# Recounting PSUM slot releases, whole-slot PSUM reads, and same-engine ordering in the gated cross-attention and FFN kernel

A Trainium2 kernel in raw Bass, reviewed for correctness before it was run.

## The reference

~~~python
import numpy as np
import jax
import jax.numpy as jnp
def _softmax(x, axis=-1):
    return jax.nn.softmax(x, axis=axis)
def _gelu(x):
    return jax.nn.gelu(x, approximate=True)
def _silu(x):
    return jax.nn.silu(x)
def _sigmoid(x):
    return jax.nn.sigmoid(x)
def _layernorm(x, axis=-1, eps=1e-05):
    m = jnp.mean(x, axis=axis, keepdims=True)
    v = jnp.var(x, axis=axis, keepdims=True)
    return (x - m) / jnp.sqrt(v + eps)
def _scatter_add(tgt, idx, src, axis=0):
    return tgt.at[idx].add(src)
def _segment_sum(src, seg, n):
    return jax.ops.segment_sum(src, seg, n)
kernel_name = 'mk_flamingo_gated_d1_seqx_r4_b0d138'
def setup_inputs(seed: int=0):
    np.random.seed(seed)
    _w = jnp.asarray
    def _rec_inputs():
        import jax
        import jax.numpy as jnp
        _rk = jax.random.key(seed)
        x = -0.000125 + 0.9999 * jax.random.normal(jax.random.fold_in(_rk, 1), (2, 512, 1024), jnp.float32)
        _lenS = 512 - jax.random.randint(jax.random.fold_in(_rk, 7), (2,), 0, max(1, 512 // 4) + 1, jnp.int32)
        _lenS2 = 1024 - jax.random.randint(jax.random.fold_in(_rk, 8), (2,), 0, max(1, 1024 // 4) + 1, jnp.int32)
        _ctx_4096P = jax.random.normal(jax.random.fold_in(_rk, 11), (2, 16, 1024), jnp.float32)
        _ctx_4096c = jax.random.dirichlet(jax.random.fold_in(_rk, 511), 0.3 * jnp.ones((16,), jnp.float32), (2, 1024))
        _ctx_4096t = jnp.einsum('bsk,bkd->bsd', _ctx_4096c, _ctx_4096P)
        _ctx_4096t = _ctx_4096t * jax.lax.rsqrt(jnp.mean(jnp.square(_ctx_4096t)) + 1e-12) * 0.953939
        ctx_4096 = -5.72187e-05 + 0.999849 * (_ctx_4096t + 0.3 * jax.random.normal(jax.random.fold_in(_rk, 611), (2, 1024, 1024), jnp.float32))
        _g = jax.random.normal(jax.random.fold_in(_rk, 9001), (2, 1), jnp.float32)
        _g = jnp.sign(_g) * jnp.maximum(jnp.abs(_g), 1.0) + (_g == 0) * 1.0
        g_xattn = _g[0]
        g_ffn = _g[1]
        return (x, ctx_4096, g_xattn, g_ffn)
    x, ctx_4096, g_xattn, g_ffn = _rec_inputs()
    def _L0_xattn_setup():
        import jax, jax.numpy as jnp
        import numpy as np
        QMIN = 0.0
        QMAX = 255.0
        def fake_quant(x, scale, zp):
            s = scale.reshape(())
            z = zp.reshape(())
            q = jnp.clip(jnp.round(x / s + z), QMIN, QMAX)
            return (q - z) * s
        key = jax.random.key(seed)
        k1, k2 = jax.random.split(key)
        B, M, K, N = (4, 512, 1024, 1024)
        x1 = jax.random.normal(k1, (B, M, K), dtype=jnp.float32)
        x2 = jax.random.normal(k2, (B, K, N), dtype=jnp.float32)
        x1_scale = jnp.full((1,), 8.0 / 255.0, dtype=jnp.float32)
        x1_zp = jnp.full((1,), 128.0, dtype=jnp.float32)
        x2_scale = jnp.full((1,), 8.0 / 255.0, dtype=jnp.float32)
        x2_zp = jnp.full((1,), 128.0, dtype=jnp.float32)
        return {'x1': x1, 'x2': x2, 'x1_scale': x1_scale, 'x1_zp': x1_zp, 'x2_scale': x2_scale, 'x2_zp': x2_zp}
    _L0_xattn_all = _L0_xattn_setup()
    _L0_xattn_in = {k: v for k, v in _L0_xattn_all.items() if k in ('x1_scale', 'x1_zp', 'x2_scale', 'x2_zp')}
    del _L0_xattn_all
    def _L0_ffn_setup():
        import jax, jax.numpy as jnp
        import numpy as np
        H, FF = (1024, 3584)
        B, S = (4, 512)
        key = jax.random.key(seed)
        ks = jax.random.split(key, 7)
        x = jax.random.normal(ks[0], (B, S, H), dtype=jnp.float32)
        gate_t = jax.random.randint(ks[1], (FF, H), -1, 2, dtype=jnp.int32)
        up_t = jax.random.randint(ks[2], (FF, H), -1, 2, dtype=jnp.int32)
        down_t = jax.random.randint(ks[3], (H, FF), -1, 2, dtype=jnp.int32)
        gate_s = jax.random.uniform(ks[4], (FF,), jnp.float32, 0.01, 0.1)
        up_s = jax.random.uniform(ks[5], (FF,), jnp.float32, 0.01, 0.1)
        down_s = jax.random.uniform(ks[6], (H,), jnp.float32, 0.01, 0.1)
        return {'x': x, 'gate_t': gate_t, 'up_t': up_t, 'down_t': down_t, 'gate_s': gate_s, 'up_s': up_s, 'down_s': down_s}
    _L0_ffn_all = _L0_ffn_setup()
    _L0_ffn_in = {k: v for k, v in _L0_ffn_all.items() if k in ('gate_t', 'up_t', 'down_t', 'gate_s', 'up_s', 'down_s')}
    del _L0_ffn_all
    return {'x': x, 'ctx_4096': ctx_4096, 'g_xattn': g_xattn, 'g_ffn': g_ffn, 'L0_xattn_x1_scale': _L0_xattn_in['x1_scale'], 'L0_xattn_x1_zp': _L0_xattn_in['x1_zp'], 'L0_xattn_x2_scale': _L0_xattn_in['x2_scale'], 'L0_xattn_x2_zp': _L0_xattn_in['x2_zp'], 'L0_ffn_gate_t': _L0_ffn_in['gate_t'], 'L0_ffn_up_t': _L0_ffn_in['up_t'], 'L0_ffn_down_t': _L0_ffn_in['down_t'], 'L0_ffn_gate_s': _L0_ffn_in['gate_s'], 'L0_ffn_up_s': _L0_ffn_in['up_s'], 'L0_ffn_down_s': _L0_ffn_in['down_s']}
def reference(x, ctx_4096, g_xattn, g_ffn, L0_xattn_x1_scale, L0_xattn_x1_zp, L0_xattn_x2_scale, L0_xattn_x2_zp, L0_ffn_gate_t, L0_ffn_up_t, L0_ffn_down_t, L0_ffn_gate_s, L0_ffn_up_s, L0_ffn_down_s):
    import jax
    import jax.numpy as jnp
    def _L0_xattn_ref(x1, x2, x1_scale, x1_zp, x2_scale, x2_zp):
        import jax, jax.numpy as jnp
        import numpy as np
        QMIN = 0.0
        QMAX = 255.0
        def fake_quant(x, scale, zp):
            s = scale.reshape(())
            z = zp.reshape(())
            q = jnp.clip(jnp.round(x / s + z), QMIN, QMAX)
            return (q - z) * s
        q1 = fake_quant(x1, x1_scale, x1_zp)
        q2 = fake_quant(x2, x2_scale, x2_zp)
        return jnp.matmul(q1, q2)
    def _L0_ffn_ref(x, gate_t, up_t, down_t, gate_s, up_s, down_s):
        import jax, jax.numpy as jnp
        import numpy as np
        H, FF = (1024, 3584)
        B, S = (4, 512)
        Bb, Ss, Hh = x.shape
        x_flat = x.reshape(Bb * Ss, Hh)
        gate_w = gate_t.astype(jnp.float32) * gate_s[:, None]
        up_w = up_t.astype(jnp.float32) * up_s[:, None]
        down_w = down_t.astype(jnp.float32) * down_s[:, None]
        gate_out = x_flat @ gate_w.T
        up_out = x_flat @ up_w.T
        hidden = jax.nn.silu(gate_out) * up_out
        out_flat = hidden @ down_w.T
        return out_flat.reshape(Bb, Ss, -1)
    x = x + jnp.tanh(g_xattn[0]) * _L0_xattn_ref(_layernorm(x, axis=-1), ctx_4096, L0_xattn_x1_scale, L0_xattn_x1_zp, L0_xattn_x2_scale, L0_xattn_x2_zp)
    x = x + jnp.tanh(g_ffn[0]) * _L0_ffn_ref(_layernorm(x, axis=-1), L0_ffn_gate_t, L0_ffn_up_t, L0_ffn_down_t, L0_ffn_gate_s, L0_ffn_up_s, L0_ffn_down_s)
    return x
_drawn_inputs = setup_inputs
def setup_inputs(seed=0):
    import zlib
    import numpy as np
    out = dict(_drawn_inputs(seed))
    spreads = {}
    factors = {}
    for name, (base, spread) in spreads.items():
        noise = np.random.default_rng([zlib.crc32(name.encode()), seed]).standard_normal(out[name].shape)
        drawn = base * np.exp(spread * noise) if base else spread * noise
        out[name] = jnp.asarray(drawn.astype(out[name].dtype))
    for name, factor in factors.items():
        out[name] = (out[name] * factor).astype(out[name].dtype)
    return out
~~~

## The kernel before

This version failed with a data race:

~~~text
RaceCondition: Single-core race (core 0)
WRITE(down) without proper synchronization with prior op WRITE(down) which is Activation instruction #18, but this WRITE is only synchronized with Activation instructions through #15.
Prior Instruction I-3140 : ACT Activation wait:S[a_ready]>=1 out=[dt.float32@down_set+10240:[[14336, 128], [1, 1024]], dt.float32@rows_set:[[4, 128], [1, 1]]] in=[dt.float16@down_set+16384:[[28672, 128], [1, 1024]], 0, 1, 0] func=ActivationFunctionType.Copy  update:S[rows_ready]++1
Current Instruction I-3142 : ACT Activation wait:S[a_ready]>=2 out=[dt.float32@down_set+10240:[[14336, 128], [1, 1024]], dt.float32@rows_set+1:[[4, 128], [1, 1]]] in=[dt.float16@down_set+17408:[[28672, 128], [1, 1024]], 0, 1, 0] func=ActivationFunctionType.Copy  update:S[rows_ready]++1
~~~

~~~python
from contextlib import ExitStack
import concourse.bass as bass
from concourse import mybir
ALU = mybir.AluOpType
ACT = mybir.ActivationFunctionType
AX = mybir.AxisListType
F32 = mybir.dt.float32
F16 = mybir.dt.float16
I32 = mybir.dt.int32
RMAX = bass.bass_isa.ReduceOp.max
P = 128
HALF = 512
EPS = 1e-5
MAGIC = 1.5 * 2.0 ** 23
QMIN, QMAX, QMID = 0.0, 255.0, 128.0
XSCALE = 1024.0
SEED = float(0x5F3759DF)
def flamingo_block(nc, x, ctx_in, gu_t, down_t, gate_s, up_s, down_s,
                   g_xattn, g_ffn, s1, z1, s2, z2, out):
    B, S, H = x.shape
    FT = gu_t.shape[0]
    KT = H // P
    TT = S // P
    NH = H // HALF
    FX = 16
    U = 4
    assert B == 2 and TT == 4 and NH == 2 and S == HALF and FT % U == 0 and FX == TT * U
    USE_A = [0, 3 + TT + 1 + TT + FX - 1]
    USE_X = [USE_A[0] + 4, USE_A[1] + 4]
    USE_T0 = USE_X[0] + TT
    USE_G0 = USE_T0 + TT
    USE_A[1] = USE_G0 + FX
    USE_X[1] = USE_A[1] + 4
    USE_G0B = USE_X[1] + TT
    USE_D0 = USE_G0B + FT - FX
    USE_G1 = USE_D0 + 2 * TT
    USE_D1 = USE_G1 + FT
    assert all(u % 4 == 0 for u in (USE_A[0], USE_X[0], USE_T0, USE_G0, USE_A[1], USE_X[1],
                                    USE_G0B, USE_D0, USE_G1, USE_D1))
    x_rows = x.rearrange("b (t p) h -> (b t) p h", p=P)
    out_rows = out.rearrange("b (t p) h -> (b t) p h", p=P)
    ctx_rows = ctx_in.rearrange("b (k p) n -> b k p n", p=P)
    with ExitStack() as stack:
        def sb(name, shape, dt):
            return stack.enter_context(nc.sbuf_tensor(name, shape, dt))
        def sem(name):
            return stack.enter_context(nc.semaphore(name))
        ps = stack.enter_context(nc.psum_tensor("ps", [P, 4, 2, HALF], F32))
        ps_all = ps[:, :, :, :].rearrange("p s h n -> p (s h n)")
        ps16 = ps_all.bitcast(F16).rearrange("p (s h n) -> p s h n", s=4, h=2)
        hid = sb("hid", [P, FT, 2, HALF], F16)
        down = sb("down", [P, FT, H], F16)
        ring = sb("ring", [P, 2, 2, KT, P], F16)
        xT = sb("xT", [P, KT, 2, S], F16)
        x1 = sb("x1", [P, B * TT, H], F32)
        gu_stage = sb("gu_stage", [P, 2, 2 * H], I32)
        down_stage = sb("down_stage", [P, H], I32)
        silu = sb("silu", [P, 2, HALF], F32)
        hfull = sb("hfull", [P, 2, HALF], F32)
        down_scale = sb("down_scale", [P, H], F32)
        dtmp = sb("dtmp", [P, 2, HALF], F32)
        hid_tail = hid[:, FX:FT, :, :].rearrange("p f a n -> p (f a n)")
        q_ctx = hid_tail[:, 0:KT * H].rearrange("p (k n) -> p k n", k=KT)
        aT = hid_tail[:, KT * H:KT * H + KT * S].rearrange("p (k n) -> p k n", k=KT)
        down_head = down[:, 0:FX, :].rearrange("p f n -> p (f n)").bitcast(F32)
        ctx0_stage = down_head.rearrange("p (k n) -> p k n", k=KT)
        down_tail = down[:, FX:FT, :].rearrange("p f n -> p (f n)")
        a_q = down_tail[:, 0:TT * H].rearrange("p (t n) -> p t n", t=TT)
        tail32 = down_tail[:, TT * H:].bitcast(F32).rearrange("p (c n) -> p c n", n=H)
        xq_tmp, col_corr = tail32[:, 0, :], tail32[:, 1, :]
        ctx1_stage = tail32[:, 2:4, :]
        xq_tmps0 = [xq_tmp, tail32[:, 2, :], tail32[:, 3, :]]
        cross_tmp = tail32[:, 2, :]
        y_own = silu[:, :, :].rearrange("p a n -> p (a n)")
        hl_own = hfull[:, :, :].rearrange("p a n -> p (a n)").bitcast(F16).rearrange("p (c n) -> p c n", c=2)
        y_spare = ctx0_stage[:, 0, :]
        hl_spare = down[:, 2:4, :]
        ident = sb("ident", [P, P], F16)
        ones = sb("ones", [P, P], F16)
        scal = sb("scal", [P, 6], F32)
        S1, Z1, S2, Z2, GX, GF = (scal[:, j:j + 1] for j in range(6))
        der = sb("der", [P, 16], F32)
        R1, R2, C1, C2, KC, CC, TX, TF, BND, POW, IPW, DSC, MG, MU, NG, NU = (der[:, j:j + 1] for j in range(16))
        mm_in = der[:, 12:14]
        mm_out = sb("mm_out", [P, 2], F32)
        gus = sb("gus", [P, 2, FT], F32)
        gs_eff = sb("gs_eff", [P, FT], F32)
        us_eff = sb("us_eff", [P, FT], F32)
        stats = sb("stats", [P, 2, 6], F32)
        meanvar = sb("meanvar", [P, 2], F32)
        nt = sb("nt", [P, 4], F32)
        ln1 = sb("ln1", [P, TT, 2], F32)
        ln2 = sb("ln2", [P, B * TT, 2], F32)
        rows = sb("rows", [P, TT], F32)
        rowc = sb("rowc", [P, 1], F32)
        consts_in = sem("consts_in")
        down_scale_in = sem("down_scale_in")
        x_in = [sem(f"x_in{t}") for t in range(B * TT)]
        ctx0_in = [sem(f"ctx0_in{k}") for k in range(KT)]
        ctx1_in = [sem(f"ctx1_in{j}") for j in range(2)]
        gu_in = [sem(f"gu_in{j}") for j in range(2)]
        down_in = sem("down_in")
        out_done = sem("out_done")
        pool_step = sem("pool_step")
        ident_ready = sem("ident_ready")
        scale_max = sem("scale_max")
        dve_step = sem("dve_step")
        act_step = sem("act_step")
        consts_ready = sem("consts_ready")
        tanh_ready = sem("tanh_ready")
        maxes_ready = sem("maxes_ready")
        ln1_ready = sem("ln1_ready")
        xq_affine = sem("xq_affine")
        a_ready = sem("a_ready")
        rows_ready = sem("rows_ready")
        ctx_affine = sem("ctx_affine")
        q_ready = sem("q_ready")
        a_turned = sem("a_turned")
        cross_done = sem("cross_done")
        y_ready = sem("y_ready")
        hi_ready = sem("hi_ready")
        lo_ready = sem("lo_ready")
        y_turned = sem("y_turned")
        xT_hi = sem("xT_hi")
        slot_free = sem("slot_free")
        gate_cast = sem("gate_cast")
        up_cast = sem("up_cast")
        down_cast = sem("down_cast")
        gate_done = sem("gate_done")
        up_done = sem("up_done")
        silu_ready = sem("silu_ready")
        hid_hi = sem("hid_hi")
        hid_lo = sem("hid_lo")
        down_done = sem("down_done")
        out_ready = sem("out_ready")
        block = stack.enter_context(nc.Block())
        @block.sync
        def _(sp):
            for src, dst in ((s1, S1), (z1, Z1), (s2, S2), (z2, Z2), (g_xattn, GX), (g_ffn, GF)):
                sp.dma_start(dst, src.partition_broadcast(P)).then_inc(consts_in, 16)
            sp.dma_start(gus[:, 0, :], gate_s).then_inc(consts_in, 16)
            sp.dma_start(gus[:, 1, :], up_s).then_inc(consts_in, 16)
            for t in range(TT):
                sp.dma_start(x1[:, t, :], x_rows[t]).then_inc(x_in[t], 16)
            for k in range(KT):
                sp.dma_start(ctx0_stage[:, k, :], ctx_rows[0, k]).then_inc(ctx0_in[k], 16)
            sp.dma_start(down_scale[:, :], down_s.partition_broadcast(P)).then_inc(down_scale_in, 16)
            for f in range(2):
                sp.dma_start(gu_stage[:, f, :], gu_t[f]).then_inc(gu_in[f], 16)
            for t in range(TT, 2 * TT):
                sp.dma_start(x1[:, t, :], x_rows[t]).then_inc(x_in[t], 16)
            def load_gu(count, f, j):
                sp.wait_ge(gate_cast, count - 1)
                sp.wait_ge(up_cast, count - 1)
                sp.dma_start(gu_stage[:, j % 2, :], gu_t[f]).then_inc(gu_in[j % 2], 16)
            def load_down(f, first=False):
                if not first:
                    sp.wait_ge(down_cast, f)
                sp.dma_start(down_stage[:, :], down_t[f]).then_inc(down_in, 16)
            def turn_a(i, first):
                for j in range(U):
                    if j % 2 == 0:
                        if not first:
                            sp.wait_ge(q_ready, KT + 2 * i + j // 2 - 1)
                        else:
                            sp.wait_ge(y_ready, TT)
                        sp.dma_start(ctx1_stage[:, j // 2, :], ctx_rows[1, 2 * i + j // 2])\
                            .then_inc(ctx1_in[j // 2], 16)
                    load_down(i * U + j, first=first and j == 0)
                    load_gu(i * U + j + 2, i * U + j + 2, j)
            turn_a(0, True)
            with sp.Fori(1, FX // U) as i:
                turn_a(i, False)
            with sp.Fori(FX // U, FT // U - 1) as i:
                for j in range(U):
                    load_down(i * U + j)
                    load_gu(i * U + j + 2, i * U + j + 2, j)
            for j in range(U):
                f = FT - U + j
                load_down(f)
                load_gu(f + 2, (f + 2) % FT, j)
            with sp.Fori(0, FT // U - 1) as i:
                for j in range(U):
                    load_gu(i * U + j + 2 + FT, i * U + j + 2, j)
            for j in range(U - 2):
                f = FT - U + j
                load_gu(f + 2 + FT, f + 2, j)
        @block.gpsimd
        def _(pool):
            nc.gpsimd.memset(ident[:, :], 0.0).then_inc(pool_step, 1)
            nc.gpsimd.memset(ones[:, :], 1.0).then_inc(ident_ready, 1)
            pool.wait_ge(pool_step, 1)
            nc.gpsimd.affine_select(out=ident[:, :], in_=ident[:, :], compare_op=ALU.not_equal, fill=1.0,
                                    base=0, pattern=[[-1, P]], channel_multiplier=1).then_inc(ident_ready, 1)
            pool.wait_ge(maxes_ready, 2)
            nc.gpsimd.partition_all_reduce(mm_out[:, :], mm_in, P, RMAX).then_inc(scale_max, 1)
        @block.tensor
        def _(pe):
            def quantised_transposes(b):
                for t, (use, bank) in enumerate(((0, 0), (0, 1), (1, 0), (2, 0))):
                    use += USE_A[b]
                    pe.wait_ge(a_ready, b * TT + t + 1)
                    if bank == 0 and use >= 4:
                        pe.wait_ge(slot_free, use - 3)
                    for k in range(KT):
                        mm = pe.transpose(ps16[:, use % 4, bank, k * P:(k + 1) * P],
                                          a_q[:, t, k * P:(k + 1) * P], ident[:, :])
                    mm.then_inc(a_turned, 1)
            def cross_k(b, t, k):
                slot = (USE_X[b] + t) % 4
                lhs = ones[:, :] if t < 0 else aT[:, k, t * P:(t + 1) * P]
                for n in range(NH):
                    mm = pe.matmul(ps[:, slot, n, :], lhs, q_ctx[:, k, n * HALF:(n + 1) * HALF],
                                   start=(k == 0), stop=(k == KT - 1))
                if k == KT - 1:
                    mm.then_inc(cross_done, 1)
            def cross(b):
                if b == 1:
                    pe.wait_ge(slot_free, USE_X[b] - 4)
                for k in range(KT):
                    pe.wait_ge(q_ready, b * KT + k + 1)
                    cross_k(b, -1, k)
                    for t in range(TT - 1):
                        if k == 0:
                            pe.wait_ge(slot_free, USE_X[b] + t - 3)
                            if t == 0:
                                pe.wait_ge(slot_free, USE_X[b] - 1)
                        cross_k(b, t, k)
                pe.wait_ge(slot_free, USE_X[b])
                for k in range(KT):
                    cross_k(b, TT - 1, k)
            def y_transposes(b, t, slot, spare, use):
                hl = hl_spare if spare else hl_own
                pe.wait_ge(lo_ready, b * TT + t + 1)
                pe.wait_ge(slot_free, use - 3)
                for part in range(2):
                    for k in range(KT):
                        mm = pe.transpose(ps16[:, slot, part, k * P:(k + 1) * P],
                                          hl[:, part, k * P:(k + 1) * P], ident[:, :])
                mm.then_inc(y_turned, 1)
            def gate_up(count, use, j):
                pe.wait_ge(slot_free, use - 3)
                for g, cast, done in ((0, gate_cast, gate_done), (1, up_cast, up_done)):
                    pe.wait_ge(cast, count + 1)
                    for k in range(KT):
                        for part in range(2):
                            mm = pe.matmul(ps[:, j, g, :], ring[:, j % 2, g, k, :], xT[:, k, part, :],
                                           start=(k == 0 and part == 0),
                                           stop=(k == KT - 1 and part == 1))
                    mm.then_inc(done, 1)
            def down_tile(t, slot, use):
                pe.wait_ge(slot_free, use - 3)
                for f in range(FT):
                    for part in range(2):
                        for n in range(NH):
                            mm = pe.matmul(ps[:, slot, n, :], hid[:, f, part, bass.ts(t, P)],
                                           down[:, f, n * HALF:(n + 1) * HALF],
                                           start=(f == 0 and part == 0),
                                           stop=(f == FT - 1 and part == 1))
                mm.then_inc(down_done, 1)
            pe.wait_ge(ident_ready, 2)
            quantised_transposes(0)
            cross(0)
            for t in range(TT):
                y_transposes(0, t, t, t % 2, USE_T0 + t)
            pe.wait_ge(slot_free, USE_G0)
            pe.wait_ge(xT_hi, TT)
            with pe.Fori(0, FX // U) as i:
                for j in range(U):
                    gate_up(i * U + j, USE_G0 + i * U + j, j)
            quantised_transposes(1)
            cross(1)
            with pe.Fori(FX // U, FT // U) as i:
                for j in range(U):
                    gate_up(i * U + j, USE_G0B - FX + i * U + j, j)
            pe.wait_ge(hid_lo, FT)
            pe.wait_ge(hid_hi, FT)
            pe.wait_ge(down_cast, FT)
            with pe.Fori(0, TT // 2) as i:
                for j in range(2):
                    down_tile(i * 2 + j, 2 * j, USE_D0 + 4 * i + 2 * j)
                    pe.wait_ge(xT_hi, 2 * i + j + TT - 1)
                    y_transposes(1, i * 2 + j, 2 * j + 1, 0, USE_D0 + 4 * i + 2 * j + 1)
            pe.wait_ge(slot_free, USE_G1)
            pe.wait_ge(xT_hi, 2 * TT)
            with pe.Fori(0, FT // U) as i:
                for j in range(U):
                    gate_up(FT + i * U + j, USE_G1 + i * U + j, j)
            pe.wait_ge(hid_lo, 2 * FT)
            pe.wait_ge(hid_hi, 2 * FT)
            with pe.Fori(0, TT // 2) as i:
                for j in range(2):
                    down_tile(i * 2 + j, i * 2 + j,
                              USE_D1 + i * 2 + j)
        @block.scalar
        def _(act):
            def affine(dst, src, scale, bias):
                return nc.scalar.activation(dst, src, ACT.Identity, scale=scale, bias=bias)
            def rows_affine(b, t, tmp, step):
                act.wait_ge(ln1_ready, b * TT + t + 1)
                affine(tmp, x1[:, b * TT + t, :], ln1[:, t, 0:1], ln1[:, t, 1:2]).then_inc(act_step, 1)
                act.wait_ge(act_step, step + 1)
                affine(tmp, tmp, R1, Z1).then_inc(xq_affine, 1)
            def row_sums(b, t, tmp):
                act.wait_ge(a_ready, b * TT + t + 1)
                nc.scalar.activation(tmp, a_q[:, t, :], ACT.Copy,
                                     accum_out=rows[:, t:t + 1] if isinstance(t, int) else rows[:, bass.ds(t, 1)]
                                     ).then_inc(rows_ready, 1)
            def ctx_aff(stage):
                affine(stage, stage, R2, Z2).then_inc(ctx_affine, 1)
            def high_part(n, y, hl):
                act.wait_ge(y_ready, n + 1)
                nc.scalar.copy(hl[:, 0, :], y).then_inc(hi_ready, 1)
            def xT_copy(n, t, slot):
                act.wait_ge(y_turned, n + 1)
                nc.scalar.copy(xT[:, :, 0, bass.ts(t, P)],
                               ps16[:, slot, 0, :].rearrange("p (k m) -> p k m", k=KT)).then_inc(xT_hi, 1)
            def cast_gate(count, j):
                act.wait_ge(gu_in[j % 2], 16 * (count // 2 + 1) if isinstance(count, int)
                            else (count - j % 2) * 8 + 16)
                nc.scalar.copy(ring[:, j % 2, 0, :, :].rearrange("p k m -> p (k m)"),
                               gu_stage[:, j % 2, 0:H]).then_inc(gate_cast, 1)
            def hidden_step(count, f, use, j, cast=True):
                act.wait_ge(gate_done, count + 1)
                act.wait_ge(slot_free, use - 1)
                nc.scalar.activation(silu[:, j % 2, :], ps[:, j, 0, :], ACT.Silu,
                                     scale=gs_eff[:, bass.ds(f, 1)]).then_inc(silu_ready, 1)
                if cast:
                    cast_gate(count + 2, j)
                act.wait_ge(slot_free, use + 1)
                nc.scalar.copy(hid[:, f, 0, :], hfull[:, j % 2, :]).then_inc(hid_hi, 1)
            act.wait_ge(consts_in, 16 * 8)
            nc.scalar.activation(der[:, 6:8], scal[:, 4:6], ACT.Tanh).then_inc(tanh_ready, 1)
            act.wait_ge(consts_ready, 1)
            for t in range(TT):
                if t >= 3:
                    act.wait_ge(a_ready, t - 2)
                rows_affine(0, t, xq_tmps0[t % 3], t)
                for k in (2 * t, 2 * t + 1):
                    act.wait_ge(ctx0_in[k], 16)
                    ctx_aff(ctx0_stage[:, k, :])
            act.wait_ge(a_ready, TT)
            for t in range(TT):
                row_sums(0, t, xq_tmp)
            cast_gate(0, 0)
            cast_gate(1, 1)
            for t in range(TT):
                if t >= 2:
                    act.wait_ge(y_turned, t - 1)
                high_part(t, y_spare if t % 2 else y_own, hl_spare if t % 2 else hl_own)
                if t >= 1:
                    xT_copy(t - 1, t - 1, t - 1)
            xT_copy(TT - 1, TT - 1, TT - 1)
            act.wait_ge(consts_ready, 2)
            with act.Fori(0, FX // U) as i:
                for j in range(U):
                    hidden_step(i * U + j, i * U + j, USE_G0 + i * U + j, j)
                    if j == 1:
                        rows_affine(1, i, xq_tmp, i + TT)
                    if j == 3:
                        row_sums(1, i, xq_tmp)
                    if j in (0, 2):
                        act.wait_ge(ctx1_in[j // 2], (i + 1) * 16)
                        ctx_aff(ctx1_stage[:, j // 2, :])
            with act.Fori(FX // U, FT // U) as i:
                for j in range(U):
                    hidden_step(i * U + j, i * U + j, USE_G0B - FX + i * U + j, j)
            with act.Fori(0, TT // 2) as i:
                for j in range(2):
                    t = i * 2 + j
                    act.wait_ge(y_turned, t + TT)
                    high_part(t + TT, y_own, hl_own)
                    xT_copy(t + TT, t, 2 * j + 1)
                    act.wait_ge(out_ready, t + 1)
                    act.dma_start(out_rows[t], x1[:, t, :]).then_inc(out_done, 16)
            with act.Fori(0, FT // U - 1) as i:
                for j in range(U):
                    hidden_step(FT + i * U + j, i * U + j, USE_G1 + i * U + j, j)
            for j in range(U):
                f = FT - U + j
                hidden_step(FT + f, f, USE_G1 + f, j, cast=j < U - 2)
            with act.Fori(TT, 2 * TT) as t:
                act.wait_ge(out_ready, t + 1)
                act.dma_start(out_rows[t], x1[:, t, :]).then_inc(out_done, 16)
            act.wait_ge(out_done, 16 * 2 * TT)
        @block.vector
        def _(dve):
            chain = [0]
            def link(ins, base=None):
                chain[0] += 1
                ins.then_inc(dve_step, 1)
                dve.wait_ge(dve_step, chain[0] if base is None else base + chain[0])
            V = nc.vector
            def inv_std(rowtile, base=None):
                V.bn_stats(stats[:, 0, :], rowtile[:, 0:HALF])
                link(V.bn_stats(stats[:, 1, :], rowtile[:, HALF:H]), base)
                link(V.bn_aggr(meanvar[:, :], stats[:, :, :].rearrange("p a s -> p (a s)")), base)
                link(V.tensor_scalar(nt[:, 0:1], meanvar[:, 1:2], EPS, None, ALU.add), base)
                V.tensor_scalar(nt[:, 1:2], nt[:, 0:1], -0.5, None, ALU.mult)
                link(V.tensor_scalar(nt[:, 2:3].bitcast(I32), nt[:, 0:1].bitcast(I32), 1, None,
                                     ALU.logical_shift_right), base)
                link(V.tensor_scalar(nt[:, 2:3].bitcast(I32), nt[:, 2:3].bitcast(I32), -1.0, SEED,
                                     ALU.mult, ALU.add), base)
                for _ in range(3):
                    link(V.scalar_tensor_tensor(nt[:, 3:4], nt[:, 2:3], nt[:, 1:2], nt[:, 2:3],
                                                ALU.mult, ALU.mult), base)
                    link(V.scalar_tensor_tensor(nt[:, 2:3], nt[:, 3:4], 1.5, nt[:, 2:3],
                                                ALU.add, ALU.mult), base)
            def first_norm(b, t, base=None):
                inv_std(x1[:, b * TT + t, :], base)
                V.tensor_copy(ln1[:, t, 0:1], nt[:, 2:3])
                V.scalar_tensor_tensor(ln1[:, t, 1:2], meanvar[:, 0:1], -1.0, nt[:, 2:3],
                                       ALU.mult, ALU.mult).then_inc(ln1_ready, 1)
            def quantise(tmp, dst, done, base=None):
                link(V.tensor_scalar(tmp, tmp, QMIN, QMAX, ALU.max, ALU.min), base)
                V.tensor_scalar(dst, tmp, MAGIC, -(MAGIC + QMID), ALU.add, ALU.add).then_inc(done, 1)
            def column_corr(b):
                dve.wait_ge(cross_done, b * (TT + 1) + 1)
                slot = (USE_X[b] - 1) % 4
                V.tensor_scalar(col_corr[:, 0:HALF], ps[:, slot, 0, :], C1, KC, ALU.mult, ALU.add)
                V.tensor_scalar(col_corr[:, HALF:H], ps[:, slot, 1, :], C1, KC, ALU.mult,
                                ALU.add).then_inc(slot_free, 1)
            def residual(b, t):
                T, slot = b * TT + t, (USE_X[b] + t) % 4
                link(V.tensor_scalar(rowc[:, :], rows[:, t:t + 1], C2, None, ALU.mult))
                dve.wait_ge(cross_done, b * (TT + 1) + t + 2)
                dve.wait_ge(slot_free, USE_X[b])
                V.scalar_tensor_tensor(cross_tmp[:, 0:HALF], ps[:, slot, 0, :], rowc[:, :],
                                       col_corr[:, 0:HALF], ALU.add, ALU.add)
                V.scalar_tensor_tensor(cross_tmp[:, HALF:H], ps[:, slot, 1, :], rowc[:, :],
                                       col_corr[:, HALF:H], ALU.add, ALU.add).then_inc(slot_free, 1)
                dve.wait_ge(slot_free, USE_X[b] + t + 1)
                link(V.scalar_tensor_tensor(x1[:, T, :], cross_tmp, CC, x1[:, T, :], ALU.mult, ALU.add))
                inv_std(x1[:, T, :])
                V.tensor_scalar(ln2[:, T, 1:2], nt[:, 2:3], XSCALE, None, ALU.mult)
                link(V.tensor_copy(ln2[:, T, 0:1], meanvar[:, 0:1]))
            def second_norm(n, y):
                if isinstance(n, int):
                    mean, scale = ln2[:, n, 0:1], ln2[:, n, 1:2]
                else:
                    mean, scale = ln2[:, n, 0:1], ln2[:, n, 1:2]
                V.tensor_scalar(y, x1[:, n, :], mean, scale, ALU.subtract, ALU.mult).then_inc(y_ready, 1)
            def low_part(n, y, hl):
                dve.wait_ge(y_ready, n + 1)
                dve.wait_ge(hi_ready, n + 1)
                V.tensor_tensor(hl[:, 1, :], y, hl[:, 0, :], ALU.subtract).then_inc(lo_ready, 1)
            def xT_copy(n, t, slot):
                dve.wait_ge(y_turned, n + 1)
                V.tensor_copy(xT[:, :, 1, bass.ts(t, P)],
                              ps16[:, slot, 1, :].rearrange("p (k m) -> p k m", k=KT)).then_inc(slot_free, 1)
            def aT_copies(b):
                for t, (use, bank) in enumerate(((0, 0), (0, 1), (1, 0), (2, 0))):
                    dve.wait_ge(a_turned, b * TT + t + 1)
                    ins = V.tensor_copy(aT[:, :, t * P:(t + 1) * P],
                                        ps16[:, (USE_A[b] + use) % 4, bank, :].rearrange("p (k m) -> p k m", k=KT))
                    if t > 0:
                        ins.then_inc(slot_free, 1)
            def cast_up(count, j):
                dve.wait_ge(gu_in[j % 2], 16 * (count // 2 + 1) if isinstance(count, int)
                            else (count - j % 2) * 8 + 16)
                V.tensor_copy(ring[:, j % 2, 1, :, :].rearrange("p k m -> p (k m)"),
                              gu_stage[:, j % 2, H:2 * H]).then_inc(up_cast, 1)
            def cast_down(f):
                dve.wait_ge(down_in, f * 16 + 16)
                V.tensor_copy(down[:, f, :], down_stage[:, :]).then_inc(down_cast, 1)
            def hidden_step(count, f, use, j, cast=True):
                dve.wait_ge(up_done, count + 1)
                dve.wait_ge(silu_ready, count + 1)
                V.scalar_tensor_tensor(hfull[:, j % 2, :], ps[:, j, 1, :], us_eff[:, bass.ds(f, 1)],
                                       silu[:, j % 2, :], ALU.mult, ALU.mult).then_inc(slot_free, 1)
                if cast:
                    cast_up(count + 2, j)
                dve.wait_ge(slot_free, use + 1)
                dve.wait_ge(hid_hi, count + 1)
                V.tensor_tensor(hid[:, f, 1, :], hfull[:, j % 2, :], hid[:, f, 0, :],
                                ALU.subtract).then_inc(hid_lo, 1)
            def finish(b, t, slot):
                n = t + b * TT
                dve.wait_ge(down_done, n + 1)
                V.tensor_tensor(dtmp[:, 0, :], ps[:, slot, 0, :], down_scale[:, 0:HALF], ALU.mult)
                V.tensor_tensor(dtmp[:, 1, :], ps[:, slot, 1, :], down_scale[:, HALF:H],
                                ALU.mult).then_inc(slot_free, 1)
                dve.wait_ge(slot_free, (USE_D0 + 2 * t if b == 0 else USE_D1 + t) + 1)
                V.tensor_tensor(x1[:, n, :], dtmp[:, :, :].rearrange("p a n -> p (a n)"), x1[:, n, :],
                                ALU.add).then_inc(out_ready, 1)
            dve.wait_ge(consts_in, 16 * 8)
            V.reciprocal(R1, S1)
            V.reciprocal(R2, S2)
            V.tensor_scalar(C1, Z1, -1.0, QMID, ALU.mult, ALU.add)
            link(V.tensor_scalar(C2, Z2, -1.0, QMID, ALU.mult, ALU.add))
            V.scalar_tensor_tensor(KC, C1, float(H), C2, ALU.mult, ALU.mult)
            dve.wait_ge(tanh_ready, 1)
            link(V.scalar_tensor_tensor(CC, TX, S1, S2, ALU.mult, ALU.mult))
            V.tensor_reduce(MG, gus[:, 0, :], AX.X, ALU.max)
            V.tensor_reduce(MU, gus[:, 1, :], AX.X, ALU.max)
            V.tensor_reduce(NG, gus[:, 0, :], AX.X, ALU.min)
            link(V.tensor_reduce(NU, gus[:, 1, :], AX.X, ALU.min))
            V.scalar_tensor_tensor(MG, NG, -1.0, MG, ALU.mult, ALU.max).then_inc(maxes_ready, 1)
            V.scalar_tensor_tensor(MU, NU, -1.0, MU, ALU.mult, ALU.max).then_inc(maxes_ready, 1)
            V.tensor_scalar(gs_eff[:, :], gus[:, 0, :], 1.0 / XSCALE, None, ALU.mult).then_inc(consts_ready, 1)
            for t in range(TT):
                dve.wait_ge(x_in[t], 16)
                first_norm(0, t)
            for t in range(TT):
                dve.wait_ge(xq_affine, t + 1)
                quantise(xq_tmps0[t % 3], a_q[:, t, :], a_ready)
            aT_copies(0)
            for k in range(KT):
                dve.wait_ge(ctx_affine, k + 1)
                quantise(ctx0_stage[:, k, :], q_ctx[:, k, :], q_ready)
            dve.wait_ge(down_scale_in, 16)
            dve.wait_ge(scale_max, 1)
            link(V.scalar_tensor_tensor(BND, mm_out[:, 0:1], float(H) * H, mm_out[:, 1:2], ALU.mult, ALU.mult))
            link(V.tensor_scalar(BND, BND, 1e-30, None, ALU.max))
            link(V.tensor_scalar(IPW.bitcast(I32), BND.bitcast(I32), 0x7F800000, None, ALU.bitwise_and))
            link(V.reciprocal(POW, IPW))
            V.tensor_scalar(POW, POW, 2.0 ** 14, None, ALU.mult)
            link(V.tensor_scalar(IPW, IPW, 2.0 ** -14, None, ALU.mult))
            V.tensor_scalar(us_eff[:, :], gus[:, 1, :], POW, 1.0 / XSCALE, ALU.mult, ALU.mult)
            link(V.tensor_scalar(DSC, TF, IPW, None, ALU.mult))
            V.tensor_scalar(down_scale[:, :], down_scale[:, :], DSC, None, ALU.mult).then_inc(consts_ready, 1)
            cast_up(0, 0)
            cast_up(1, 1)
            ys, hls = (y_own, y_spare), (hl_own, hl_spare)
            column_corr(0)
            for t in range(TT + 1):
                if t < TT:
                    dve.wait_ge(rows_ready, TT)
                    residual(0, t)
                if t >= 1:
                    low_part(t - 1, ys[(t - 1) % 2], hls[(t - 1) % 2])
                if t < TT:
                    if t >= 2:
                        dve.wait_ge(hi_ready, t - 1)
                        dve.wait_ge(lo_ready, t - 1)
                    second_norm(t, ys[t % 2])
                if t >= 2:
                    xT_copy(t - 2, t - 2, t - 2)
            xT_copy(TT - 1, TT - 1, TT - 1)
            base, chain[0] = chain[0], 0
            PER = 14
            with dve.Fori(0, FX // U) as i:
                for j in range(U):
                    hidden_step(i * U + j, i * U + j, USE_G0 + i * U + j, j)
                    cast_down(i * U + j)
                    if j == 0:
                        for t in range(TT):
                            dve.wait_ge(x_in[TT + t], 16)
                        first_norm(1, i, i * PER + base)
                    if j == 2:
                        dve.wait_ge(xq_affine, i + TT + 1)
                        quantise(xq_tmp, a_q[:, i, :], a_ready, i * PER + base)
                    if j in (1, 3):
                        dve.wait_ge(ctx_affine, 2 * i + KT + j // 2 + 1)
                        quantise(ctx1_stage[:, j // 2, :], q_ctx[:, 2 * i + j // 2, :], q_ready, i * PER + base)
            assert chain[0] == PER, chain[0]
            chain[0] = base + (FX // U) * PER
            aT_copies(1)
            column_corr(1)
            dve.wait_ge(rows_ready, 2 * TT)
            for t in range(TT):
                residual(1, t)
            with dve.Fori(FX // U, FT // U) as i:
                for j in range(U):
                    hidden_step(i * U + j, i * U + j, USE_G0B - FX + i * U + j, j)
                    cast_down(i * U + j)
            with dve.Fori(0, TT // 2) as i:
                for j in range(2):
                    t = i * 2 + j
                    dve.wait_ge(lo_ready, t + TT)
                    dve.wait_ge(hi_ready, t + TT)
                    if j == 0:
                        dve.wait_ge(hid_hi, FT)
                        dve.wait_ge(hid_lo, FT)
                    second_norm(t + TT, y_own)
                    low_part(t + TT, y_own, hl_own)
                    finish(0, t, 2 * j)
                    xT_copy(t + TT, t, 2 * j + 1)
            with dve.Fori(0, FT // U - 1) as i:
                for j in range(U):
                    hidden_step(FT + i * U + j, i * U + j, USE_G1 + i * U + j, j)
            for j in range(U):
                f = FT - U + j
                hidden_step(FT + f, f, USE_G1 + f, j, cast=j < U - 2)
            with dve.Fori(0, TT) as t:
                finish(1, t, t)
def kernel(**inputs):
    import numpy as np
    import concourse.bacc as bacc
    from concourse.bass_utils import run_bass_kernel_spmd
    P = 128
    get = {k: np.asarray(v) for k, v in inputs.items()}
    gate_t, up_t, down_t = (get[f"L0_ffn_{n}_t"] for n in ("gate", "up", "down"))
    FF, H = gate_t.shape
    FT, KT = FF // P, H // P
    def by_tile(w):
        return w.reshape(FT, P, KT, P).transpose(0, 3, 2, 1).reshape(FT, P, 1, KT * P)
    arrays = {
        "x": get["x"],
        "ctx": get["ctx_4096"],
        "gate_up": np.concatenate([by_tile(gate_t), by_tile(up_t)], axis=2).reshape(FT, P, 2 * KT * P),
        "down": down_t.T.reshape(FT, P, H),
        "gate_s": get["L0_ffn_gate_s"].reshape(FT, P).T,
        "up_s": get["L0_ffn_up_s"].reshape(FT, P).T,
        "down_s": get["L0_ffn_down_s"],
        "g_xattn": get["g_xattn"],
        "g_ffn": get["g_ffn"],
        "s1": get["L0_xattn_x1_scale"],
        "z1": get["L0_xattn_x1_zp"],
        "s2": get["L0_xattn_x2_scale"],
        "z2": get["L0_xattn_x2_zp"],
    }
    arrays = {k: np.ascontiguousarray(v) for k, v in arrays.items()}
    nc = bacc.Bacc("TRN2", target_bir_lowering=False, num_devices=1)
    args = [nc.dram_tensor(f"in_{k}", v.shape, mybir.dt.from_np(v.dtype), kind="ExternalInput").ap()
            for k, v in arrays.items()]
    out = nc.dram_tensor("out", arrays["x"].shape, F32, kind="ExternalOutput").ap()
    flamingo_block(nc, *args, out)
    return run_bass_kernel_spmd(nc, [{f"in_{k}": v for k, v in arrays.items()}], core_ids=[0]).results[0]["out"]
~~~

## The change

The change orders the successive ScalarE row-sum passes that share one scratch row, and orders reuse of the output scratch in `finish`. It takes the y transposes out of the `slot_free` numbering: their consumption is now tracked by `xT_hi` and a new `xT_lo`, and every use base is recomputed. It also merges pairs of half-row VectorE operations into single operations that read both PSUM banks of a slot.

~~~diff
--- before.py
+++ after.py
@@ -24,20 +24,17 @@
     NH = H // HALF
     FX = 16
     U = 4
     assert B == 2 and TT == 4 and NH == 2 and S == HALF and FT % U == 0 and FX == TT * U
-    USE_A = [0, 3 + TT + 1 + TT + FX - 1]
-    USE_X = [USE_A[0] + 4, USE_A[1] + 4]
-    USE_T0 = USE_X[0] + TT
-    USE_G0 = USE_T0 + TT
+    USE_A, USE_X = [0, 0], [4, 0]
+    USE_G0 = USE_X[0] + TT
     USE_A[1] = USE_G0 + FX
     USE_X[1] = USE_A[1] + 4
     USE_G0B = USE_X[1] + TT
     USE_D0 = USE_G0B + FT - FX
-    USE_G1 = USE_D0 + 2 * TT
+    USE_G1 = USE_D0 + TT
     USE_D1 = USE_G1 + FT
-    assert all(u % 4 == 0 for u in (USE_A[0], USE_X[0], USE_T0, USE_G0, USE_A[1], USE_X[1],
-                                    USE_G0B, USE_D0, USE_G1, USE_D1))
+    assert all(u % 4 == 0 for u in (USE_X[0], USE_G0, USE_A[1], USE_X[1], USE_G0B, USE_D0, USE_G1, USE_D1))
     x_rows = x.rearrange("b (t p) h -> (b t) p h", p=P)
     out_rows = out.rearrange("b (t p) h -> (b t) p h", p=P)
     ctx_rows = ctx_in.rearrange("b (k p) n -> b k p n", p=P)
     with ExitStack() as stack:
@@ -121,8 +118,9 @@
         hi_ready = sem("hi_ready")
         lo_ready = sem("lo_ready")
         y_turned = sem("y_turned")
         xT_hi = sem("xT_hi")
+        xT_lo = sem("xT_lo")
         slot_free = sem("slot_free")
         gate_cast = sem("gate_cast")
         up_cast = sem("up_cast")
         down_cast = sem("down_cast")
@@ -228,12 +226,11 @@
                         cross_k(b, t, k)
                 pe.wait_ge(slot_free, USE_X[b])
                 for k in range(KT):
                     cross_k(b, TT - 1, k)
-            def y_transposes(b, t, slot, spare, use):
+            def y_transposes(b, t, slot, spare):
                 hl = hl_spare if spare else hl_own
                 pe.wait_ge(lo_ready, b * TT + t + 1)
-                pe.wait_ge(slot_free, use - 3)
                 for part in range(2):
                     for k in range(KT):
                         mm = pe.transpose(ps16[:, slot, part, k * P:(k + 1) * P],
                                           hl[:, part, k * P:(k + 1) * P], ident[:, :])
@@ -247,10 +244,10 @@
                             mm = pe.matmul(ps[:, j, g, :], ring[:, j % 2, g, k, :], xT[:, k, part, :],
                                            start=(k == 0 and part == 0),
                                            stop=(k == KT - 1 and part == 1))
                     mm.then_inc(done, 1)
-            def down_tile(t, slot, use):
-                pe.wait_ge(slot_free, use - 3)
+            def down_tile(t, slot, freed):
+                pe.wait_ge(slot_free, freed)
                 for f in range(FT):
                     for part in range(2):
                         for n in range(NH):
                             mm = pe.matmul(ps[:, slot, n, :], hid[:, f, part, bass.ts(t, P)],
@@ -261,10 +258,11 @@
             pe.wait_ge(ident_ready, 2)
             quantised_transposes(0)
             cross(0)
             for t in range(TT):
-                y_transposes(0, t, t, t % 2, USE_T0 + t)
-            pe.wait_ge(slot_free, USE_G0)
+                pe.wait_ge(slot_free, USE_X[0] + t + 1)
+                y_transposes(0, t, t, t % 2)
+            pe.wait_ge(xT_lo, TT)
             pe.wait_ge(xT_hi, TT)
             with pe.Fori(0, FX // U) as i:
                 for j in range(U):
                     gate_up(i * U + j, USE_G0 + i * U + j, j)
@@ -277,12 +275,15 @@
             pe.wait_ge(hid_hi, FT)
             pe.wait_ge(down_cast, FT)
             with pe.Fori(0, TT // 2) as i:
                 for j in range(2):
-                    down_tile(i * 2 + j, 2 * j, USE_D0 + 4 * i + 2 * j)
+                    down_tile(i * 2 + j, 2 * j, USE_D0 + 2 * i + j - 1)
                     pe.wait_ge(xT_hi, 2 * i + j + TT - 1)
-                    y_transposes(1, i * 2 + j, 2 * j + 1, 0, USE_D0 + 4 * i + 2 * j + 1)
+                    pe.wait_ge(xT_lo, 2 * i + j + TT - 1)
+                    pe.wait_ge(slot_free, USE_D0)
+                    y_transposes(1, i * 2 + j, 2 * j + 1, 0)
             pe.wait_ge(slot_free, USE_G1)
+            pe.wait_ge(xT_lo, 2 * TT)
             pe.wait_ge(xT_hi, 2 * TT)
             with pe.Fori(0, FT // U) as i:
                 for j in range(U):
                     gate_up(FT + i * U + j, USE_G1 + i * U + j, j)
@@ -290,9 +291,9 @@
             pe.wait_ge(hid_hi, 2 * FT)
             with pe.Fori(0, TT // 2) as i:
                 for j in range(2):
                     down_tile(i * 2 + j, i * 2 + j,
-                              USE_D1 + i * 2 + j)
+                              USE_D1 + i * 2 + j - 3)
         @block.scalar
         def _(act):
             def affine(dst, src, scale, bias):
                 return nc.scalar.activation(dst, src, ACT.Identity, scale=scale, bias=bias)
@@ -302,8 +303,10 @@
                 act.wait_ge(act_step, step + 1)
                 affine(tmp, tmp, R1, Z1).then_inc(xq_affine, 1)
             def row_sums(b, t, tmp):
                 act.wait_ge(a_ready, b * TT + t + 1)
+                if not (isinstance(t, int) and b * TT + t == 0):
+                    act.wait_ge(rows_ready, b * TT + t)
                 nc.scalar.activation(tmp, a_q[:, t, :], ACT.Copy,
                                      accum_out=rows[:, t:t + 1] if isinstance(t, int) else rows[:, bass.ds(t, 1)]
                                      ).then_inc(rows_ready, 1)
             def ctx_aff(stage):
@@ -393,8 +396,9 @@
             V = nc.vector
             def inv_std(rowtile, base=None):
                 V.bn_stats(stats[:, 0, :], rowtile[:, 0:HALF])
                 link(V.bn_stats(stats[:, 1, :], rowtile[:, HALF:H]), base)
+                V.memset(nt[:, 3:4], 0.0)
                 link(V.bn_aggr(meanvar[:, :], stats[:, :, :].rearrange("p a s -> p (a s)")), base)
                 link(V.tensor_scalar(nt[:, 0:1], meanvar[:, 1:2], EPS, None, ALU.add), base)
                 V.tensor_scalar(nt[:, 1:2], nt[:, 0:1], -0.5, None, ALU.mult)
                 link(V.tensor_scalar(nt[:, 2:3].bitcast(I32), nt[:, 0:1].bitcast(I32), 1, None,
@@ -416,20 +420,17 @@
                 V.tensor_scalar(dst, tmp, MAGIC, -(MAGIC + QMID), ALU.add, ALU.add).then_inc(done, 1)
             def column_corr(b):
                 dve.wait_ge(cross_done, b * (TT + 1) + 1)
                 slot = (USE_X[b] - 1) % 4
-                V.tensor_scalar(col_corr[:, 0:HALF], ps[:, slot, 0, :], C1, KC, ALU.mult, ALU.add)
-                V.tensor_scalar(col_corr[:, HALF:H], ps[:, slot, 1, :], C1, KC, ALU.mult,
-                                ALU.add).then_inc(slot_free, 1)
+                V.tensor_scalar(col_corr, ps[:, slot, :, :].rearrange("p a n -> p (a n)"), C1, KC,
+                                ALU.mult, ALU.add).then_inc(slot_free, 1)
             def residual(b, t):
                 T, slot = b * TT + t, (USE_X[b] + t) % 4
                 link(V.tensor_scalar(rowc[:, :], rows[:, t:t + 1], C2, None, ALU.mult))
                 dve.wait_ge(cross_done, b * (TT + 1) + t + 2)
                 dve.wait_ge(slot_free, USE_X[b])
-                V.scalar_tensor_tensor(cross_tmp[:, 0:HALF], ps[:, slot, 0, :], rowc[:, :],
-                                       col_corr[:, 0:HALF], ALU.add, ALU.add)
-                V.scalar_tensor_tensor(cross_tmp[:, HALF:H], ps[:, slot, 1, :], rowc[:, :],
-                                       col_corr[:, HALF:H], ALU.add, ALU.add).then_inc(slot_free, 1)
+                V.scalar_tensor_tensor(cross_tmp, ps[:, slot, :, :].rearrange("p a n -> p (a n)"), rowc[:, :],
+                                       col_corr, ALU.add, ALU.add).then_inc(slot_free, 1)
                 dve.wait_ge(slot_free, USE_X[b] + t + 1)
                 link(V.scalar_tensor_tensor(x1[:, T, :], cross_tmp, CC, x1[:, T, :], ALU.mult, ALU.add))
                 inv_std(x1[:, T, :])
                 V.tensor_scalar(ln2[:, T, 1:2], nt[:, 2:3], XSCALE, None, ALU.mult)
@@ -446,9 +447,9 @@
                 V.tensor_tensor(hl[:, 1, :], y, hl[:, 0, :], ALU.subtract).then_inc(lo_ready, 1)
             def xT_copy(n, t, slot):
                 dve.wait_ge(y_turned, n + 1)
                 V.tensor_copy(xT[:, :, 1, bass.ts(t, P)],
-                              ps16[:, slot, 1, :].rearrange("p (k m) -> p k m", k=KT)).then_inc(slot_free, 1)
+                              ps16[:, slot, 1, :].rearrange("p (k m) -> p k m", k=KT)).then_inc(xT_lo, 1)
             def aT_copies(b):
                 for t, (use, bank) in enumerate(((0, 0), (0, 1), (1, 0), (2, 0))):
                     dve.wait_ge(a_turned, b * TT + t + 1)
                     ins = V.tensor_copy(aT[:, :, t * P:(t + 1) * P],
@@ -475,13 +476,14 @@
                 V.tensor_tensor(hid[:, f, 1, :], hfull[:, j % 2, :], hid[:, f, 0, :],
                                 ALU.subtract).then_inc(hid_lo, 1)
             def finish(b, t, slot):
                 n = t + b * TT
+                dve.wait_ge(out_ready, n)
                 dve.wait_ge(down_done, n + 1)
-                V.tensor_tensor(dtmp[:, 0, :], ps[:, slot, 0, :], down_scale[:, 0:HALF], ALU.mult)
-                V.tensor_tensor(dtmp[:, 1, :], ps[:, slot, 1, :], down_scale[:, HALF:H],
+                V.tensor_tensor(dtmp[:, :, :], ps[:, slot, :, :],
+                                down_scale[:, :].rearrange("p (a n) -> p a n", a=2),
                                 ALU.mult).then_inc(slot_free, 1)
-                dve.wait_ge(slot_free, (USE_D0 + 2 * t if b == 0 else USE_D1 + t) + 1)
+                dve.wait_ge(slot_free, (USE_D0 + t if b == 0 else USE_D1 + t) + 1)
                 V.tensor_tensor(x1[:, n, :], dtmp[:, :, :].rearrange("p a n -> p (a n)"), x1[:, n, :],
                                 ALU.add).then_inc(out_ready, 1)
             dve.wait_ge(consts_in, 16 * 8)
             V.reciprocal(R1, S1)
~~~

## The check

The check is the build for the chip, then a run in the instruction-level simulator with its race detector on. The run must end, and the outputs must be finite and agree with the reference within bounds. The ways it can end:

A. it passes
B. a data race: two accesses to the same memory (SBUF, PSUM or DRAM) that nothing orders, a PSUM bank conflict among them
C. a semaphore race: a wait that different increments can meet, or an increment or clear that is not ordered with a wait and can change what the wait sees
D. deadlock or hang: instructions wait on each other for ever, whether the build finds the cycle, the simulator stops, or the run times out
E. NaN or inf turns up in an output or on the way
F. wrong values: finite, but they differ from the reference by more than the check allows
G. a read of memory that was never written or still holds another tile's data, or an access out of bounds
H. the build refuses the kernel: no space, an operand or instruction that the hardware rules do not allow, or a check of the builder such as low-precision accumulation
I. the chip stops the program with an error

## The review, before the run

**Reported race.** `row_sums` now waits `rows_ready >= b*TT+t`, the completion of the previous pass, so the WAW on `xq_tmp` is ordered. In the batch-1 loop, `rows_affine(1, i+1, xq_tmp)` also overwrites the previous `row_sums` output. Before it, ScalarE passes `act.wait_ge(slot_free, use + 1)` for the next trip's j=0. VectorE made that increment after `silu_ready` from a Silu issued later than the row sum, so this pair is ordered too.

**slot_free totals (VectorE is the only incrementer).**
- `aT_copies(0)` gives 1–3, `column_corr(0)` 4, residuals 5–8, and 16 hidden steps 9–24.
- `aT_copies(1)` gives 25–27, `column_corr(1)` 28, residuals 29–32, and 12 hidden steps 33–44.
- `finish(0)` gives 45–48, 28 hidden steps 49–76, and `finish(1)` 77–80.
- The bases work out to USE_G0=8, USE_A[1]=24, USE_X[1]=28, USE_G0B=32, USE_D0=44, USE_G1=48 and USE_D1=76. Every `use + 1` self-wait matches its own increment, and the modulo-4 assertion holds.

**PSUM reuse.**
- Batch-0 y transposes wait 5+t, which is residual t's release of slot t. The first gate then waits `xT_lo` and `xT_hi` >= 4.
- `down_tile` batch 0 waits 43, 44, 45, 46. Slots 0 and 2 were released at 41 and 43, then by `finish(0,0)` and `finish(0,1)` at 45 and 46.
- y transposes in slots 1 and 3 wait for 44 and for both copy counters >= 3+t. That covers the copies of tile t-2 in the same slot.
- Batch-1 gate waits 48 and both counters >= 8. `down_tile` batch 1 waits 73+t, the exact release of slot t.
- ScalarE reads bank 0 and VectorE bank 1 in the gate and xT phases. The merged reads span both banks of one slot, which neither PE nor ScalarE touches then. The Trainium skill's advanced-details page allows one instruction to read several PSUM banks.

**VectorE chains.**
- The new `memset(nt[:, 3:4])` follows a linked instruction and precedes several links before the next write of that column. It is unlinked, so PER stays 11+3=14.
- `col_corr` and `cross_tmp` are guarded by the `USE_X[b]` and `USE_X[b]+t+1` waits.
- `dtmp` reuse is closed by `wait_ge(out_ready, n)`; n=0 is trivially met.

**Aliases.**
- `hl_spare` and `y_spare` lie in `down[:, 0:4]`. Before `cast_down` writes there, VectorE has waited `hi_ready` 4 and `y_turned` 4.
- `a_q` and `tail32` are overwritten only after `a_turned` 8 and `rows_ready` 8.
- `q_ctx` and `aT` in `hid_tail` are overwritten only after `gate_done` or `up_done` 17, which follows `cross(1)`.
- `y_own` and `hl_own` are entered in the down phase after `hid_hi` and `hid_lo` 28. They are left through the PE waits on `lo_ready` and the copies.

**DMA counts.** Gate/up loads are 2+28+24+2=56, so each `gu_in` ends at 448, matching the final cast wait. `down_stage` has one load in flight. Context reloads wait for the exact quantise count, `KT+2i+j//2-1`.

**Progress.** In the down phase, PE runs tile t without needing the current y. VectorE produces y and the low part, then waits `down_done`. PE then turns y, and both copies follow. `finish` precedes VectorE's `xT_copy`, and PE's transposes do not wait for that finish. The trip-by-trip chain SP→cast→PE→Silu→VectorE closes without a cycle.

**Numerics.** Clip-then-round equals round-then-clip at integer bounds, and quantised values are exact in fp16. y times 1024 stays well under the fp16 range. The power-of-two factor bounds hidden values below 2^15. hi+lo keeps about 22 bits. The correction terms expand (a+C1)(c+C2) correctly.

**Least trusted place.** The recounted `slot_free` bases and the down-phase y transposes deserve the least trust. They now rely on three counters, and most of that code lies beyond the earlier stop. No open pair was found there.

Chances: A 0.73, B 0.10, C 0.02, D 0.04, E 0.02, F 0.04, G 0.01, H 0.03, I 0.01.

Forecast: A.

## The result

The version passed the check.

## Why

**The reported race.** The earlier run stopped on two ScalarE passes, I-3140 and I-3142, that both write the scratch at `down_set+10240`. The detector counted ScalarE only "through #15", while the earlier write was #18. ScalarE's own program order was therefore not accepted as ordering.

`row_sums` now has `act.wait_ge(rows_ready, b * TT + t)`, which is the count left by the previous pass. Waiting for one more would have made each pass wait for its own increment. The run with this line passed, and this is the only change that a shown failure ties to a cause.

**The release count.** VectorE alone increments `slot_free`:
- `aT_copies(0)`, `column_corr(0)` and `residual(0, t)` bring it to 8.
- Sixteen hidden steps bring it to 24.
- The batch-1 cross phase brings it to 32, and twelve more hidden steps to 44.
- `finish(0, ...)` brings it to 48, then 28 hidden steps to 76 and the last finishes to 80.

The bases 8, 24, 28, 32, 44, 48 and 76 follow these totals. Since `xT_copy` no longer increments `slot_free`, `USE_G1 = USE_D0 + TT` had to shrink with it. Left at `2 * TT`, it would be 52. PE would wait for 52 before the batch-1 gates, while only those gates' hidden steps could take the count past 48. That would be a hang (not run).

**The handover to the gates.** In `finish`, the release precedes VectorE's `xT_copy`, so `slot_free` 48 does not say that the last low half of `xT` has been written. `pe.wait_ge(xT_lo, 2 * TT)` says that, and `xT_hi` covers ScalarE's half. Batch 0 needs `pe.wait_ge(xT_lo, TT)` for the same reason, because residual 3 already brings the count to 8. Without these lines, PE could read `xT` ahead of the copy (not run).

**Slots in the down phase.** `down_tile` waits for 43, 44, 45 and 46. Slots 0 and 2 were released at 41 and 43, and the two finishes then release them at 45 and 46. The transposes use slots 1 and 3 and wait for 44.

Their reuse two tiles later is guarded by both copy counters at `2 * i + j + TT - 1`. It is also implied by `lo_ready`. VectorE reaches the low part of tile 2 only after its copy of tile 0, and that low part waits for `hi_ready`, which ScalarE raises after its own copy of tile 0.

**Merged reads.** `column_corr`, `residual` and `finish` now read both banks of one slot in one instruction. PE writes slot 3 again only after `pe.wait_ge(slot_free, USE_X[b])`, which the correction raises on completion. ScalarE reads a slot's bank 0 in the y phase only after `y_turned`, and that follows the slot's residual.

**Scratch and chain count.** `dve.wait_ge(out_ready, n)` holds the next `dtmp` write until the previous addition has finished. The new `memset` is not linked, so a trip still makes 11 + 3 = 14 links, which `assert chain[0] == PER` checks. Linking it would have given 15 and stopped the build.

**Not settled.** The earlier run stopped at the row sums, so it does not show whether the old release numbering, the old half-row operations or the old `dtmp` reuse would have failed. No run leaves out one change at a time. The purpose of the `memset` does not show either.

## On a chip

The Trainium skill's page "ScalarE: Activation LUTs" describes activation functions as piecewise-cubic tables, each generated to an error budget of its own. No chip run is shown, so status codes and timing there are open.

## The review in hindsight

The forecast was right. The step that decided it was the full tally of `slot_free`, 8, 24, 32, 44, 48, 76 and 80, set against every base and every self-wait. The review paired this with the observation that "`row_sums` now waits `rows_ready >= b*TT+t`".

It also followed the reported hazard one step further, to the next trip's `rows_affine` overwriting the row-sum output. It found the order through a later Silu and VectorE's increment.

One point could have been sharper. The review ranked the down-phase transposes among the least trusted places because "They now rely on three counters". `lo_ready` alone already implies that both copies of the tile two back have finished. The waits that carry more weight are `xT_lo` before the first batch-0 gate loop and before the batch-1 gate loop, where `slot_free` can be complete before the last copy. The review listed those waits without saying why `slot_free` could not replace them.

## What to carry to other kernels

When a consumer is taken out of a shared release counter, recompute every later base and self-wait from the new running total, and check what the old counter also guaranteed about data. Here the release count no longer says that the low half of `xT` has been written, so a separate count must.

When one engine writes the same scratch twice in a row, look for a wait on the first write's completion: the earlier run was rejected for lacking exactly that on ScalarE. The Trainium skill's page "VectorE: DVE Perf Modes" likewise warns that program order on one engine does not make a read after a write safe.
